# A change to a kernel

A Trainium2 kernel in raw Bass. Each change is traced through the code before it is run; then its result is given, and at the end why.

## The inputs

The reference program's inputs, by name, type and shape:

~~~text
x: float32 [12500, 16]
src: int32 [412500]
dst: int32 [412500]
edge_attr_8: float32 [412500, 8]
edge_weight1: float32 [412500, 1]
L0_gnn_edge_w: float32 [3, 8, 256]
L0_gnn_edge_b: float32 [3, 256]
L0_gnn_root_w: float32 [3, 16, 16]
L0_gnn_root_b: float32 [3, 16]
L0_gnn_bn_gamma: float32 [2, 16]
L0_gnn_bn_beta: float32 [2, 16]
L0_gnn_pred_w: float32 [16, 16]
L0_gnn_pred_b: float32 [16]
L1_gnn_W: float32 [16, 16]
L1_gnn_b: float32 [16]
~~~

## The kernel

This version passes the check below. Parts that the changes do not touch are left out, as marked.

~~~python
import numpy as np
import concourse.bass as bass
from concourse import mybir
from contextlib import ExitStack
F32, BF16, F16, I32 = mybir.dt.float32, mybir.dt.bfloat16, mybir.dt.float16, mybir.dt.int32
F32R = mybir.dt.float32r
ALU = mybir.AluOpType
ACT = mybir.ActivationFunctionType
AX = mybir.AxisListType
P = 128
N, D, EF, E, LAYERS = 12500, 16, 8, 412500, 3
FB = EF + 1
ROW = FB * D
ZONES = 4
NEAR = 25
NB = ZONES * NEAR
LANES = N // NB
DIGITS = P - LANES
NPAD = NB * P
T = 26
CHUNKS = 124
STREAM = T * CHUNKS
EPAD = P * STREAM
SLOTS = 2
GB = 5
GROUPS = NB // GB
CW = ROW + D
PER_BANK = 512 // CW
TP_CONV, TP_MAX = 11, 12
TP_KEYS = max(TP_CONV, TP_MAX)
TH = -(-TP_CONV // 2)
LOTS = ((0, TH), (TH, TP_CONV))
TRIO = 3
PIECES = [[(k, min(TRIO, b - a - k)) for k in range(0, b - a, TRIO)] for a, b in LOTS]
HALF = 64
DEEP = TRIO * D
LOT = HALF + DEEP
BANKS = 4
HEAD = 4
ROW_SLOTS = 5
W0, W1, W2 = 104, 64, 62
KEY_LOADS = 3
LOOK = 2 * GB
LOOKS = NB // LOOK
FOUND = GB * W2
PE_EDGES = TP_KEYS * P
FAR = 2.0 ** 90
BIG = 1.5e38
ROUND = 1.5 * 2.0 ** 23
LN_EPS = BN_EPS = 1e-5
# ... lines 51 to 55 left out
    def __init__(self, sem):
        self.sem, self.n = sem, 0
def build(nc, io):
    ctx = ExitStack()
    def sb(name, shape, dt=F32):
        return ctx.enter_context(nc.sbuf_tensor(name, shape, dt))
    def sem(name):
        return Count(ctx.enter_context(nc.semaphore(name)))
    def slots(make, name, *a):
        return [make(f"{name}{s}", *a) for s in range(SLOTS)]
    with ctx:
        conv_table = nc.dram_tensor("conv_table", (NPAD, ROW), F32, kind="Internal").ap()
        max_table = nc.dram_tensor("max_table", (NPAD, D), F32, kind="Internal").ap()
        scanned = nc.dram_tensor("scanned", (EPAD, D), F32, kind="Internal").ap()
        key_rows = nc.dram_tensor("key_rows", (1 + DIGITS, CHUNKS, PE_EDGES), F16, kind="Internal").ap()
# ... lines 71 to 73 left out
        scanned_rows = scanned.rearrange("(p t) c -> p (t c)", p=P)
        src = sb("src", [P, STREAM], I32)
        same = sb("same", [P, STREAM], BF16)
        same_first = sb("same_first", [P, CHUNKS])
        x = sb("x_res", [P, NB, D])
        h = sb("h", [P, NB, D])
        agg = sb("agg", [P, NB, D])
        root = sb("root", [P, NB, D])
        tmp = sb("tmp", [P, NB, D])
        ident = sb("ident", [P, P])
        ones = sb("ones", [P, P])
        lanes = sb("lanes", [P, P])
        conv_w = sb("conv_w", [GB * D + 1, GB * CW])
        lin_w = sb("lin_w", [GB * D + 1, 2, GB * D])
        gamma = sb("gamma", [P, LAYERS - 1, D])
        beta = sb("beta", [P, LAYERS - 1, D])
        ends_i = sb("ends_i", [P, NB], I32)
        rank = sb("rank", [P, 3, NB])
        rank_i = sb("rank_i", [P, NB], I32)
        node_id = sb("node_id", [P, NB])
        row_first = sb("row_first", [W0, 1])
        row_level = sb("row_level", [W0, LOOKS])
        digits = [sb(f"digits{k}", [W0, W1 + 1], BF16) for k in range(2)]
        edge_w = sb("edge_w", [LOT, TRIO * ROW])
        stat = sb("stat", [P, NB])
        stat2 = sb("stat2", [P, NB])
# ... lines 100 to 112 left out
        carry_hi = sb("carry_hi", [P, NB, D])
        idx = slots(sb, "idx", [P, T], I32)
        G = slots(sb, "gathered", [P, T, ROW])
        attr_pair = sb("attr_pair", [P, SLOTS * T * EF])
        attr = [attr_pair[:, s * T * EF:(s + 1) * T * EF].rearrange("p (t f) -> p t f", f=EF) for s in range(SLOTS)]
        attr1 = [attr_pair[:, s * T:(s + 1) * T] for s in range(SLOTS)]
        pe_attr = slots(sb, "pe_attr", [P, TP_CONV, FB])
        msg_flat = sb("msg", [P, 448])
        msg = msg_flat[:, 0:D * T].rearrange("p (d t) -> p d t", t=T)
        flags = slots(sb, "flags", [P, D, T], BF16)
        run_pair = sb("run_pair", [P, SLOTS, T, D])
        run = [run_pair[:, s, :, :] for s in range(SLOTS)]
        parts = [sb(f"part{k}", [P, ZONES * NEAR, D], F32R) for k in range(2)]
        zone_lane = sb("zone_lane", [P, ZONES])
        hot_line = sb("hot_line", [P, 2])
        key_pair = sb("key_pair", [P, SLOTS, PE_EDGES], F16)
        keys = [key_pair[:, s, :] for s in range(SLOTS)]
        apart = slots(sb, "apart", [P, PE_EDGES], F16)
        hot_key = slots(sb, "hot_key", [P, ZONES, PE_EDGES], F32R)
        xe = slots(sb, "xe", [P, 2 * LOT])
        xeT = sb("xeT", [LOT, P])
        dst = G[1][:, :, :].rearrange("p t c -> p (t c)")[:, 0:STREAM].bitcast(I32)
        pe_src, pe_tmp = (t[0:CHUNKS, :, :].rearrange("p b d -> p (b d)")[:, 0:PE_EDGES].bitcast(I32)
                          for t in (agg, tmp))
        hs = slots(sb, "hs", [P, GB * D + 1])
        hT = slots(sb, "hT", [GB * D + 1, P])
        rows = slots(sb, "rows", [P, GB, ROW])
        g_rows = G[1][:, 0:3 * GB, :]
        row_slots = rows + [g_rows[:, k * GB:(k + 1) * GB, :] for k in range(3)]
        g_words = [g[:, :, :].rearrange("p t c -> p (t c)").bitcast(I32) for g in G]
        run_words = run_pair[:, :, :, :].rearrange("p s t d -> p (s t d)").bitcast(I32)
        found_places = [g_words[0][:, k * FOUND:(k + 1) * FOUND] for k in range(12)]
        found_places += [run_words[:, k * FOUND:(k + 1) * FOUND] for k in range(2)]
        found_places += [msg_flat[:, 0:FOUND].bitcast(I32), g_words[1][:, STREAM:STREAM + FOUND]]
        TAIL = len(found_places)
        found_places += [g_words[1][:, STREAM - k * FOUND:STREAM - (k - 1) * FOUND] for k in range(1, 4)]
        found = [found_places[g % len(found_places)].rearrange("p (b w) -> p b w", w=W2) for g in range(GROUPS)]
        look_flat = key_pair[:, :, :].rearrange("p s e -> p (s e)").bitcast(I32)
# ... lines 151 to 154 left out
        pT = [ctx.enter_context(nc.psum_tensor(f"pT{s}", [P, 512], F32)) for s in range(SLOTS)]
        pY = [ctx.enter_context(nc.psum_tensor(f"pY{s}", [P, 3, 512], F32)) for s in range(SLOTS)]
        pE = pY[0]
        pA = pT[1]
        pG = [b[:, 0:NEAR * D] for b in (pY[0][:, 2, :], pY[1][:, 0, :], pY[1][:, 1, :], pY[1][:, 2, :])]
        s_first = sem("s_first")
        s_x = sem("s_x")
        s_dst = sem("s_dst")
        s_in = sem("s_in")
        s_w = sem("s_w")
        s_init = sem("s_init")
        s_free = slots(sem, "s_free")
        s_idx = slots(sem, "s_idx")
        s_run = slots(sem, "s_run")
        s_scan = slots(sem, "s_scan")
        s_flags = slots(sem, "s_flags")
        s_runfree = sem("s_runfree")
        s_step = sem("s_step")
# ... lines 173 to 180 left out
        s_tr = slots(sem, "s_tr")
        s_hT = slots(sem, "s_hT")
# ... lines 183 to 195 left out
        s_v = sem("s_v")
# ... lines 197 to 203 left out
        def on(engine):
            return programs[engine].append
        def gate(eng, who, s, value):
            eng.wait_ge(s.sem, value)
            if who == "pool":
                eng.sem_inc(tick[who].sem, 1)
        def bump(s, n=1):
            s.n += n
            return s.n
        first_loads = [(row_first, io["row_first"]), (rows_two, io["pieces"]), (counting, io["counting"]),
                       (node_id, io["node_id"])]
        node_loads = [(x, io["x"]), (ident, io["ident"]), (conv_w, io["conv_w"][0]), (root, io["digit_rows"])]
        dst_loads = [(dst, io["dst"])]
        loads = [(pe_src, io["pe_src"]), (src, io["src"]), (lanes, io["lanes"]),
                 (ones, io["real"]), (lin_w, io["lin_w"]), (gamma, io["gamma"]), (beta, io["beta"]),
                 (edge_i, io["borders"]), (zone_lane, io["zone_lane"]), (hot_line, io["hot_line"]),
                 (row_i, io["borders_row"]), (edge_w, io["edge_w"][0])]
        def sync_start(e):
            for lot, s in ((first_loads, s_first), (node_loads, s_x), (dst_loads, s_dst), (loads, s_in)):
                for tile, ap in lot:
                    e.dma_start(tile[tuple(slice(None) for _ in tile.shape)], ap).then_inc(s.sem, 16)
        on("sync")(sync_start)
        bump(s_in, 16 * len(loads))
        IN_ALL = s_in.n
        FIRST_ALL = bump(s_first, 16 * len(first_loads))
        NODE_ALL = bump(s_x, 16 * len(node_loads))
        DST_ALL = bump(s_dst, 16 * len(dst_loads))
        def step(e, ins):
            ins.then_inc(s_step.sem, 1)
            s_step.n += 1
            e.wait_ge(s_step.sem, s_step.n)
        def tt(e, out, a, b, op):
            return e.tensor_tensor(out, a, b, op)
        INIT_ALL = 2 + 4 * SLOTS
        def vector_start(e):
            for s in range(SLOTS):
                e.memset(hs[s][:, :], 1.0).then_inc(s_init.sem, 1)
                e.memset(scan[s][:, :, :], 0.0).then_inc(s_init.sem, 1)
                e.memset(pe_attr[s][:, :, :], 1.0).then_inc(s_init.sem, 1)
                e.memset(xe[s][:, :], 0.0).then_inc(s_init.sem, 1)
                e.sem_inc(s_free[s].sem, 1)
            e.memset(carry[:, D:D + 1], 1.0).then_inc(s_init.sem, 1)
            e.wait_ge(s_first.sem, FIRST_ALL)
            e.wait_ge(s_init.sem, INIT_ALL - 1)
        def vector_parts(e):
            e.wait_ge(s_x.sem, NODE_ALL)
            step(e, e.memset(parts[1][:, :, :].bitcast(F32), 0.0))
            step(e, e.tensor_copy(parts[0][:, :, :], root[:, :, :]))
        def whole_parts(e, out, of, by, middle):
            step(e, e.tensor_scalar(out, of, by, middle, ALU.mult, ALU.add))
            step(e, e.tensor_scalar(out, out, ROUND, None, ALU.add))
            step(e, e.tensor_scalar(out, out, ROUND, None, ALU.subtract))
        def vector_same(e):
            e.wait_ge(s_dst.sem, DST_ALL)
            step(e, e.memset(same[:, 0:1], 0.0))
            step(e, e.tensor_tensor(same[:, 1:STREAM], dst[:, 1:STREAM], dst[:, 0:STREAM - 1], ALU.is_equal))
            firsts = same[:, :].rearrange("p (c t) -> p c t", t=T)[:, :, 0]
            step(e, e.tensor_copy(same_first[:, :], firsts))
            e.memset(firsts, 0.0).then_inc(s_init.sem, 1)
        def vector_masks(e):
            e.wait_ge(s_in.sem, IN_ALL)
# ... lines 265 to 291 left out
        def masks_and_keys():
            on("vector")(vector_masks)
            v = s_v.n
            bump(s_v, 1 + DIGITS)
            def sync_keys(e):
                for k, (n, half) in enumerate(((0, apart[0]), (3, keys[1]), (1, apart[1]), (2, keys[0]))):
                    e.wait_ge(s_v.sem, v + k + 1)
                    e.dma_start(key_rows[n, :, :], half[0:CHUNKS, :]).then_inc(s_keys.sem, 16)
                e.wait_ge(s_keys.sem, 16 * (1 + DIGITS))
            on("sync")(sync_keys)
        def credits(name, engine, counts):
            def f(e):
                for c in counts:
                    e.sem_inc(c.sem, 1)
            on(engine)(f)
            for c in counts:
                c.n = 1
# ... lines 309 to 323 left out
        def spread(t):
            return t.unsqueeze(2).to_broadcast([P, NB, D])
# ... lines 326 to 330 left out
            def vec(e):
                step(e, e.tensor_reduce(stat[:, :], x[:, :, :], AX.X, ALU.add))
                step(e, e.tensor_scalar(stat[:, :], stat[:, :], 1.0 / D, None, ALU.mult))
                step(e, tt(e, h[:, :, :], x[:, :, :], spread(stat[:, :]), ALU.subtract))
                step(e, tt(e, tmp[:, :, :], h[:, :, :], h[:, :, :], ALU.mult))
                step(e, e.tensor_reduce(stat2[:, :], tmp[:, :, :], AX.X, ALU.add))
                e.tensor_scalar(stat2[:, :], stat2[:, :], 1.0 / D, LN_EPS, ALU.mult,
                                ALU.add).then_inc(s_v.sem, 1)
                e.wait_ge(s_a.sem, a0 + 1)
                step(e, e.reciprocal(stat2[:, :], stat[:, :]))
                step(e, tt(e, tmp[:, :, :], h[:, :, :], spread(stat2[:, :]), ALU.mult))
                step(e, e.tensor_scalar(h[:, :, :], tmp[:, :, :], 0.0, None, ALU.max))
            on("vector")(vec)
            def act(e):
                e.wait_ge(s_v.sem, v0)
                e.activation(stat[:, :], stat2[:, :], ACT.Sqrt).then_inc(s_a.sem, 1)
            on("scalar")(act)
            publish_h()
        def publish_h():
            bump(s_v)
            on("vector")(lambda e: e.memset(sink[:, :], 0.0).then_inc(s_v.sem, 1))
        def node_product(weights, width, evacuate, wait_weights=None):
            v_ready = s_v.n
            b = {k: [c.n for c in cs] for k, cs in
                 dict(hs=s_hs, tr=s_tr, hT=s_hT, mm=s_mm, rows=s_rows).items()}
            per_bank = 512 // width if width * GB > 512 else GB
            pieces = [(k, min(per_bank, GB - k)) for k in range(0, GB, per_bank)]
            it = GROUPS // SLOTS
            def act_stage(e, i, s):
                hf = h[:, :, :].rearrange("p b d -> p (b d)")
                e.copy(hs[s][:, 0:GB * D], hf[:, bass.ds((i * SLOTS + s) * GB * D, GB * D)]
                       ).then_inc(s_hs[s].sem, 1)
            def act_pair(e, i, more):
                for s in range(SLOTS):
                    gate(e, "act", s_tr[s], i + (b["tr"][s] + 1))
                    if more:
                        act_stage(e, i + 1, s)
                    gate(e, "act", s_mm[s], i + b["mm"][s])
                    e.copy(hT[s][:, :], pT[s][0:GB * D + 1, 0:P]).then_inc(s_hT[s].sem, 1)
            def act(e):
                e.wait_ge(s_v.sem, v_ready)
                for s in range(SLOTS):
                    e.wait_ge(s_tr[s].sem, b["tr"][s])
                    act_stage(e, 0, s)
                with e.Fori(0, it - 1) as i:
                    act_pair(e, i, True)
                act_pair(e, it - 1, False)
            on("scalar")(act)
            def pe_turn(e, i, s):
                gate(e, "pe", s_hs[s], i + (b["hs"][s] + 1))
                e.transpose(pT[s][0:GB * D + 1, 0:P], hs[s][:, :], ident[:, :]).then_inc(s_tr[s].sem, 1)
            def pe_pair(e, i, more):
                for s in range(SLOTS):
                    gate(e, "pe", s_hT[s], i + (b["hT"][s] + 1))
                    if more:
                        pe_turn(e, i + 1, s)
                    gate(e, "pe", s_rows[s], i + b["rows"][s])
                    for n, (k, m) in enumerate(pieces):
                        ins = e.matmul(pY[s][:, n, 0:m * width], hT[s][:, :],
                                       weights[:, k * width:(k + m) * width], start=True, stop=True)
                    ins.then_inc(s_mm[s].sem, 1)
            def pe(e):
                if wait_weights is not None:
                    e.wait_ge(wait_weights[0].sem, wait_weights[1])
                for s in range(SLOTS):
                    pe_turn(e, 0, s)
                with e.Fori(0, it - 1) as i:
                    pe_pair(e, i, True)
                pe_pair(e, it - 1, False)
            on("tensor")(pe)
            evacuate(pieces, it, b)
            for cs in (s_hs, s_tr, s_hT, s_mm, s_rows):
                for c in cs:
                    bump(c, it)
        def table_product(wait_weights):
            def evacuate(pieces, it, b):
                stored = [sem(f"s_store{len(programs['sync'])}_{r}") for r in range(ROW_SLOTS)]
                flat = root[:, :, :].rearrange("p b d -> p (b d)")
                def vec(e):
                    for g in range(GROUPS):
                        s, r = g % SLOTS, g % ROW_SLOTS
                        gate(e, "dve", s_mm[s], g // SLOTS + b["mm"][s] + 1)
                        if g >= ROW_SLOTS:
                            gate(e, "dve", stored[r], g // ROW_SLOTS * 16)
                        for n, (k, m) in enumerate(pieces):
                            ps = pY[s][:, n, 0:m * CW].rearrange("p (b c) -> p b c", c=CW)
                            e.tensor_copy(row_slots[r][:, k:k + m, :], ps[:, :, 0:ROW])
                            ins = e.tensor_copy(flat[:, g * (GB * D) + k * D:g * (GB * D) + (k + m) * D].rearrange(
                                "p (b d) -> p b d", d=D), ps[:, :, ROW:CW])
                        ins.then_inc(s_rows[s].sem, 1)
                on("vector")(vec)
                def sp(e):
                    for g in range(GROUPS):
                        s, r = g % SLOTS, g % ROW_SLOTS
                        gate(e, "sp", s_rows[s], g // SLOTS + b["rows"][s] + 1)
                        e.dma_start(conv_rows[:, g * GB:(g + 1) * GB, :], row_slots[r][:, :, :]
                                    ).then_inc(stored[r].sem, 16)
                    for r in range(ROW_SLOTS):
                        e.wait_ge(stored[r].sem, 16 * len(range(r, GROUPS, ROW_SLOTS)))
                    e.sem_inc(s_tab.sem, 1)
                on("sync")(sp)
                bump(s_tab)
            node_product(conv_w, CW, evacuate, wait_weights)
        def residual_product(weights):
            def evacuate(pieces, it, b):
                (k, m), = pieces
                flat = x[:, :, :].rearrange("p b d -> p (b d)")
                def vec(e):
                    with e.Fori(0, it) as i:
                        for s in range(SLOTS):
                            gate(e, "dve", s_mm[s], i + b["mm"][s] + 1)
                            there = flat[:, bass.ds((i * SLOTS + s) * GB * D, GB * D)]
                            e.tensor_tensor(there, there, pY[s][:, 0, 0:GB * D], ALU.add).then_inc(s_rows[s].sem, 1)
                on("vector")(vec)
            node_product(weights, D, evacuate)
        def pool_gather(name, table, width, steps, iters, ready):
            got = slots(sem, f"s_got_{name}")
            b_idx = [c.n for c in s_idx]
            def pool(e):
                for c, v in ready:
                    e.wait_ge(c.sem, v)
                with e.Fori(0, iters) as i:
                    for s in range(SLOTS):
                        gate(e, "pool", s_idx[s], i + (b_idx[s] + 1))
                        for t in range(steps):
                            e.indirect_dma_start(
                                out=G[s][:, t, 0:width], out_offset=None, in_=table[:, :],
                                in_offset=bass.IndirectOffsetOnAxis(ap=idx[s][:, t:t + 1], axis=0)
                            ).then_inc(got[s].sem, 16)
# ... lines 460 to 462 left out
            return got
        def node_gather(name, indices, table, width, ready, vec_group):
            b_free = [c.n for c in s_free]
            iters = GROUPS // SLOTS
            def act(e):
                e.wait_ge(s_ends.sem, 1)
                with e.Fori(0, iters) as i:
                    for s in range(SLOTS):
                        gate(e, "act", s_free[s], i + b_free[s])
                        e.copy(idx[s][:, 0:GB], indices[:, bass.ds((i * SLOTS + s) * GB, GB)]
                               ).then_inc(s_idx[s].sem, 1)
            on("scalar")(act)
            got = pool_gather(name, table, width, GB, iters, ready)
            def vec_pair(e, i, last):
                for s in range(SLOTS):
                    gate(e, "dve", got[s], (i + 1) * (16 * GB))
                    vec_group(e, i, s, last and s == SLOTS - 1)
            def vec(e):
                with e.Fori(0, iters - 1) as i:
                    vec_pair(e, i, False)
                vec_pair(e, iters - 1, True)
            on("vector")(vec)
        def load_keys(e, keyed, n):
            flat = key_pair[:, :, :].rearrange("p s e -> p (s e)")
            wide = P - 16
            for a, b in ((0, wide), (wide, LANES)):
                e.dma_start(flat[a:b, :], key_pairs[bass.ds(n, 1), :].to_broadcast([b - a, SLOTS * PE_EDGES])
                            ).then_inc(keyed.sem, 16)
            e.dma_start(flat[LANES:P, :], digit_pairs[:, bass.ds(n, 1), :].rearrange("k i c -> k (i c)")
                        ).then_inc(keyed.sem, 16)
        def hot_zones(e, n, s, zones, b_abs, tp):
            at = n * (2 * ZONES) + (b_abs + zones[0] * 2)
            cols = slice((TP_KEYS - tp) * P, PE_EDGES)
            gate(e, "act", s_abs, at)
            for k, z in enumerate(zones):
                e.activation(apart[k][:, cols], keys[s][:, cols], ACT.Abs, bias=zone_lane[:, z:z + 1]
                             ).then_inc(s_abs.sem, 1)
            gate(e, "act", s_abs, at + 2)
            for k, z in enumerate(zones):
                e.activation(hot_key[s][:, z, cols], apart[k][:, cols], ACT.Relu, bias=hot_line[:, 1:2],
                             scale=hot_line[:, 0:1]).then_inc(s_abs.sem, 1)
        def hots_begin(e, keyed, i, s, b_abs, tp):
            gate(e, "act", keyed, i * (16 * KEY_LOADS) + 16 * KEY_LOADS)
            hot_zones(e, i * SLOTS + s, s, (0, 1), b_abs, tp)
        def hots_end(e, i, s, b_abs, tp):
            hot_zones(e, i * SLOTS + s, s, (2, 3), b_abs, tp)
            gate(e, "act", s_abs, (i * SLOTS + s) * (2 * ZONES) + (b_abs + 2 * ZONES))
            e.sem_inc(s_hotk[s].sem, 1)
        def first_keys(name):
            keyed = sem(f"s_keyed_{name}")
            b_hotk = [c.n for c in s_hotk]
            def load(n):
                def sp(e):
                    if b_hotk[0] + n:
                        for s in range(SLOTS):
                            e.wait_ge(s_hotk[s].sem, b_hotk[s] + n)
                    load_keys(e, keyed, n)
                on("sync")(sp)
            load(0)
            return keyed, lambda: load(1)
        def first_hots(keyed, tp):
            b_gath, b_abs = s_gath.n, s_abs.n
            def act(e):
                if b_gath:
                    e.wait_ge(s_gath.sem, b_gath)
                for s in range(SLOTS):
                    hots_begin(e, keyed, 0, s, b_abs, tp)
                    hots_end(e, 0, s, b_abs, tp)
            on("scalar")(act)
        def edges(name, table, width, attr_dram, attr_width, ready, is_max, v_parts, keyed):
# ... lines 533 to 544 left out
            def after(c):
                i, s = c
                return (i, 1) if s == 0 else (i + 1, 0)
            def number(c):
                return c[0] * SLOTS + c[1]
            pair = SLOTS * T * attr_width
            def load_attr(e, i):
                e.dma_start(attr_pair[:, 0:pair], attr_dram[:, bass.ds(i * pair, pair)]).then_inc(loaded.sem, 16)
# ... lines 553 to 566 left out
            def sp(e):
                for s in range(SLOTS):
                    e.wait_ge(s_free[s].sem, b_free[s])
                load_attr(e, 0)
                with e.Fori(0, iters - 2) as i:
                    sp_body(e, i, True, True)
                sp_body(e, iters - 2, False, True)
                sp_body(e, iters - 1, False, False)
                e.sem_inc(s_tab.sem, 1)
            on("sync")(sp)
            bump(s_tab)
            def since_bank(j):
                if j >= BANKS:
                    return BANKS
                return tp + j - max(k for k in range(tp) if k % BANKS == j)
            def pe_step(e, c, j):
                i, s = c
                bank = j % BANKS
                at = (TP_KEYS - tp + j) * P
                gate(e, "pe", s_pick, number(c) * tp + (b_pick + j - since_bank(j) + 1))
                for z in range(ZONES):
                    for k, part in enumerate(parts):
                        ins = e.matmul(pG[bank], hot_key[s][:, z, at:at + P], part[:, z * NEAR:(z + 1) * NEAR, :],
                                       start=(z == 0 and k == 0), stop=(z == ZONES - 1 and k == 1))
                ins.then_inc(s_gath.sem, 1)
            def pe_turn(e, c, half):
                if is_max:
                    return
                a, b = LOTS[half]
                gate(e, "pe", s_pick, number(c) * tp + (b + b_pick))
                e.transpose(pT[0][0:LOT, 0:P], xe[c[1]][:, half * LOT:(half + 1) * LOT], ident[:, :]
                            ).then_inc(s_xt.sem, 1)
            def pe_product(e, c, half):
                if is_max:
                    return
                gate(e, "pe", s_xeT, number(c) * 2 + (half + 1 + b_xeT))
                gate(e, "pe", s_multiplied, number(c) * 2 + (half + b_mul))
                for q, (k, m) in enumerate(PIECES[half]):
                    rows_of = slice(q * HALF, q * HALF + DEEP)
                    e.matmul(pE[:, q, 0:m * ROW], xeT[rows_of, :], edge_w[rows_of, 0:m * ROW],
                             start=True, stop=True).then_inc(s_prod.sem, 1)
            def pe_hots(e, c):
                gate(e, "pe", s_hotk[c[1]], c[0] + (b_hotk[c[1]] + 1))
# ... lines 610 to 627 left out
            def pe(e):
                e.wait_ge(s_v.sem, v_parts)
                for s in range(SLOTS):
                    e.wait_ge(s_rows[s].sem, rows_taken[s])
                pe_hots(e, first)
                for j in range(HEAD):
                    pe_step(e, first, j)
                pe_body(e, first, (0, 1))
                with e.Fori(0, iters - 1) as i:
                    pe_body(e, (i, 1), (i + 1, 0))
                    pe_body(e, (i + 1, 0), (i + 1, 1))
                pe_body(e, last, None)
            on("tensor")(pe)
            def act_turn(e, c, half):
                if is_max:
                    return
                gate(e, "act", s_xt, number(c) * 2 + (half + 1 + b_xt))
                gate(e, "act", s_prod, number(c) * 4 + (2 * half + b_prod))
                e.copy(xeT[:, :], pT[0][0:LOT, 0:P]).then_inc(s_xeT.sem, 1)
            def act_factors(e, c):
                i, s = c
                gate(e, "act", loaded, i * 16 + 16)
                if is_max:
                    gate(e, "act", s_multiplied, number(c) + b_mul)
                    e.copy(pA[:, 0:T], attr1[s]).then_inc(s_factors.sem, 1)
                else:
                    gate(e, "act", s_multiplied, number(c) * 2 + (b_mul - 1))
                    e.copy(pe_attr[s][:, :, 0:EF], attr[s][:, tg:T, :]).then_inc(s_pe_factors.sem, 1)
                    gate(e, "act", s_multiplied, number(c) * 2 + b_mul)
                    e.copy(pA[:, 0:tg * EF], attr[s][:, 0:tg, :].rearrange("p t f -> p (t f)")
                           ).then_inc(s_factors.sem, 1)
            def act_flags(e, c):
                i, s = c
                gate(e, "act", s_scan[s], i + b_scan[s])
                e.copy(flags[s][:, :, :], same[:, bass.ds(number(c) * T, T)].unsqueeze(1).to_broadcast([P, D, T])
                       ).then_inc(s_flags[s].sem, 1)
            def act_store(e, c):
                i, s = c
                gate(e, "act", s_scan[s], i + (b_scan[s] + 1))
                gate(e, "act", s_runfree, i + b_rf)
                e.copy(run[s][:, :, :], scan[s][:, :, :].rearrange("p d t -> p t d")).then_inc(s_run[s].sem, 1)
            def act_body(e, c, c1, c3):
                act_turn(e, c1, 0)
                act_factors(e, c1)
                act_flags(e, c1)
                if c is not None:
                    act_store(e, c)
                if c3 is not None:
                    gate(e, "act", s_gath, number(c1) * tp + (tp + b_gath))
                    hots_begin(e, keyed, *c3, b_abs, tp)
                act_turn(e, c1, 1)
                if c3 is not None:
                    hots_end(e, *c3, b_abs, tp)
            def act(e):
                e.wait_ge(s_init.sem, INIT_ALL + is_max)
                act_body(e, None, (0, 0), (1, 0))
                act_body(e, (0, 0), (0, 1), (1, 1))
                with e.Fori(1, iters - 1) as i:
                    act_body(e, (i - 1, 1), (i, 0), (i + 1, 0))
                    act_body(e, (i, 0), (i, 1), (i + 1, 1))
                act_body(e, (iters - 2, 1), (iters - 1, 0), None)
                act_body(e, (iters - 1, 0), last, None)
                act_store(e, last)
            on("scalar")(act)
            def pick(e, c, j):
                i, s = c
                gate(e, "dve", s_gath, number(c) * tp + (b_gath + j + 1))
                at = j * D
                if not is_max:
                    half, k = divmod(j, TH)
                    at = half * LOT + k // TRIO * HALF + k % TRIO * D
                e.tensor_reduce(xe[s][:, at:at + D], pG[j % BANKS].rearrange("p (r d) -> p d r", d=D),
                                AX.X, ALU.max).then_inc(s_pick.sem, 1)
            MARKS = 3 if is_max else 4
            base = [0]
            def lot_product(e, c, half):
                i, s = c
                if half == 0:
                    gate(e, "dve", s_pe_factors, number(c) + (b_pefac + 1))
                gate(e, "dve", s_prod, number(c) * 4 + (2 * half + 2 + b_prod))
                g4 = G[s][:, :, :].rearrange("p t (d f) -> p t d f", f=FB)
                for q, (k, m) in enumerate(PIECES[half]):
                    at = LOTS[half][0] + k
                    ins = tt(e, g4[:, tg + at:tg + at + m, :, :],
                             pE[:, q, 0:m * ROW].rearrange("p (t d f) -> p t d f", d=D, f=FB),
                             pe_attr[s][:, at:at + m, :].unsqueeze(2).to_broadcast([P, m, D, FB]), ALU.mult)
                ins.then_inc(s_multiplied.sem, 1)
            def body(e, c, c1, c2, got):
# ... lines 716 to 719 left out
                def mark(ins):
                    ins.then_inc(s_step.sem, 1)
                    marks[0] += 1
                    return marks[0]
                def need(k):
                    gate(e, "dve", s_step, n * MARKS + (base[0] + k))
                def next_picks(*js):
                    for j in js:
                        if c1 is not None and j < tp:
                            pick(e, c1, j)
                def head_picks(*js):
                    for j in js:
                        if c2 is not None:
                            pick(e, c2, j)
                def pool_columns_read():
                    if c2 is not None:
                        indices(e, (i + 1, s))
                def first_row():
                    by, join = (ALU.add, ALU.max) if is_max else (ALU.mult, ALU.add)
                    return mark(e.scalar_tensor_tensor(msg[:, :, 0], scan[1 - s][:, :, T - 1],
                                                       same_first[:, bass.ds(n, 1)], msg[:, :, 0], by, join))
                def flat(t):
                    return t[:, :, :].rearrange("p d t -> p (d t)")
                def rows_of(a, b):
                    return msg[:, :, a:b].rearrange("p d t -> p t d")
# ... lines 745 to 762 left out
                    def total(a, b):
                        return mark(e.tensor_reduce(
                            rows_of(a, b), g[:, a:b, :].rearrange("p t (d f) -> p t d f", f=FB), AX.X, ALU.add))
# ... lines 766 to 785 left out
                e.tensor_tensor_scan(flat(scan[s]), flat(flags[s]), flat(msg), 0.0,
                                     ALU.add if is_max else ALU.mult,
                                     ALU.max if is_max else ALU.add).then_inc(s_scan[s].sem, 1)
                next_picks(7, 8)
                if not is_max and c1 is not None:
# ... lines 791 to 796 left out
            def indices(e, c):
                i, s = c
                return e.tensor_scalar(idx[s][:, 0:tg], src[:, bass.ds(number(c) * T, tg)],
                                       0.0, None, ALU.add).then_inc(s_idx[s].sem, 1)
# ... lines 801 to 831 left out
        def parts_of_h():
            v = bump(s_v)
            def vec(e):
                step(e, e.tensor_copy(parts[0][0:LANES, :, :], h[0:LANES, :, :]))
                step(e, tt(e, tmp[0:LANES, :, :], h[0:LANES, :, :], parts[0][0:LANES, :, :].bitcast(F32), ALU.subtract))
                e.tensor_copy(parts[1][0:LANES, :, :], tmp[0:LANES, :, :]).then_inc(s_v.sem, 1)
            on("vector")(vec)
            return v
        def hand_over_vec():
            v = bump(s_v)
            on("vector")(lambda e: e.memset(sink[:, :], 0.0).then_inc(s_v.sem, 1))
            return v
        def last_of(e, level, width, cols):
            r = rank[:, level, cols]
            step(e, e.tensor_scalar(r, r, -1.0, 0.0, ALU.add, ALU.max))
            if level:
                step(e, e.scalar_tensor_tensor(r, rank[:, level - 1, cols], float(width), r, ALU.mult, ALU.add))
        def compare(e, entries, nodes_of, out):
            shape = [P, GB, entries.shape[2]]
            hit = carry_hi[:, :, :].rearrange("p b d -> p (b d)")[:, 0:GB * shape[2]].rearrange(
                "p (b w) -> p b w", b=GB)
            step(e, tt(e, hit, entries, nodes_of.unsqueeze(2).to_broadcast(shape), ALU.is_le))
            step(e, e.tensor_reduce(out, hit, AX.X, ALU.add))
        look_banks = [pY[s][:, k, 0:GB * (W1 + 1)].rearrange("p (b w) -> p b w", w=W1 + 1)
                      for s in range(SLOTS) for k in range(2)]
        def look_digits(e):
            step(e, e.tensor_scalar(rows_high, rows_two, 7, 7, ALU.logical_shift_right, ALU.logical_shift_left))
            step(e, e.tensor_scalar(rows_low, rows_two, P - 1, None, ALU.bitwise_and))
            for part, half in zip(digits, (rows_high, rows_low)):
                tt(e, part[:, 0:W1], half[:, 0:W1], half[:, W1:2 * W1], ALU.subtract)
            e.memset(digits[0][:, W1:W1 + 1], 0.0)
            step(e, e.memset(digits[1][:, W1:W1 + 1], 1.0))
            for g in range(LOOKS):
                ins = e.tensor_scalar(row_level[:, g:g + 1], row_first[:, 0:1], -float(g * LOOK), None, ALU.add)
            step(e, ins)
        def look_ahead(e, g):
            if g >= 2:
                e.wait_ge(s_look.sem, g - 1)
            e.tensor_scalar(ahead[g % 2], counting, row_level[:, g:g + 1], None, ALU.is_ge).then_inc(s_ahead.sem, 1)
        def look_product(e, g):
            e.wait_ge(s_ahead.sem, g + 1)
            if g >= 2:
                e.wait_ge(s_ranked.sem, g - 1)
            for b in range(LOOK):
                bank, at = look_banks[g % 2 * 2 + b // GB], b % GB
                for k, part in enumerate(digits):
                    ins = e.matmul(bank[:, at, :], ahead[g % 2][:, b * P:(b + 1) * P], part[:, :],
                                   start=(k == 0), stop=(k == 1))
            ins.then_inc(s_look.sem, 1)
        def look_rank(e, g):
            e.wait_ge(s_look.sem, g + 1)
            for k in range(2):
                bank, cols = look_banks[g % 2 * 2 + k], slice(g * LOOK + k * GB, g * LOOK + (k + 1) * GB)
                compare(e, bank[:, :, 0:W1], node_id[:, cols], rank[:, 1, cols])
                step(e, e.tensor_copy(rank[:, 0, cols], bank[:, :, W1]))
            cols = slice(g * LOOK, (g + 1) * LOOK)
            last_of(e, 0, None, cols)
            last_of(e, 1, W1, cols)
            e.tensor_copy(rank_i[:, cols], rank[:, 1, cols]).then_inc(s_ranked.sem, 1)
        def look_group(*groups):
            def vec(e):
                for g in groups:
                    if g == 0:
                        look_ahead(e, 0)
                    if g + 1 < LOOKS:
                        look_ahead(e, g + 1)
                    look_rank(e, g)
            on("vector")(vec)
            def pe(e):
                for g in groups:
                    look_product(e, g)
            on("tensor")(pe)
# ... lines 904 to 918 left out
        def look_ends(groups):
            def vec(e):
                for g in groups:
                    cols = slice(g * GB, (g + 1) * GB)
                    e.wait_ge(s_found[g].sem, 16 * GB)
                    compare(e, found[g], node_id[:, cols], rank[:, 2, cols])
                    e.sem_inc(s_compared.sem, 1)
                if groups[-1] == GROUPS - 1:
                    last_of(e, 2, W2, slice(0, NB))
                    e.tensor_copy(ends_i[:, :], rank[:, 2, :]).then_inc(s_ends.sem, 1)
            on("vector")(vec)
        def nodes(name, is_max, normed=False):
# ... lines 931 to 958 left out
            def pe(e):
                e.wait_ge(s_v.sem, v0 + 1)
                e.transpose(pT[0][0:D, 0:P], state[:, :], ident[:, :]).then_inc(s_p.sem, 1)
                e.wait_ge(s_v.sem, v0 + 2)
                e.transpose(pT[1][:, 0:D], carry_row[:, :], ident[0:D, 0:D]).then_inc(s_p.sem, 1)
                e.wait_ge(s_v.sem, v0 + 3)
                for s in range(SLOTS):
# ... lines 966 to 995 left out
            def group_of(t, i, s):
                flat = t[:, :, :].rearrange("p b d -> p (b d)")
                return flat[:, bass.ds((i * SLOTS + s) * GB * D, GB * D)].rearrange("p (b d) -> p b d", d=D)
            def chunk(e, i, s, last):
                tt(e, group_of(whole, i, s), G[s][:, 0:GB, 0:D], group_of(joined, i, s), by
                   ).then_inc(s_free[s].sem, 1)
                if normed:
                    gate(e, "dve", s_free[s], i + (taken[s] + 1))
                    e.tensor_reduce(sums[:, bass.ds((i * SLOTS + s) * D, D)],
                                    group_of(agg, i, s).rearrange("p b d -> p d b"), AX.X, ALU.add
                                    ).then_inc(s_sums.sem, 1)
# ... lines 1007 to 1010 left out
            def vec_all(e):
                for s in range(SLOTS):
                    e.wait_ge(s_free[s].sem, done[s])
                if normed:
                    e.wait_ge(s_sums.sem, b_sums + GROUPS)
            on("vector")(vec_all)
        def batch_norm(layer):
            p0, v0, a0 = s_p.n, s_v.n, s_a.n
            bump(s_p, 2)
# ... lines 1020 to 1022 left out
            def over_blocks(t):
                return t.unsqueeze(1).to_broadcast([P, NB, D])
            def vec(e):
# ... lines 1026 to 1033 left out
                e.wait_ge(s_p.sem, p0 + 2)
                e.tensor_scalar(bn[:, 1, :], pT[0][:, 0:D], 1.0 / N, BN_EPS, ALU.mult, ALU.add
                                ).then_inc(s_v.sem, 1)
                e.wait_ge(s_a.sem, a0 + 1)
                step(e, e.reciprocal(bn[:, 3, :], bn[:, 2, :]))
                step(e, tt(e, bn[:, 3, :], bn[:, 3, :], gamma[:, layer, :], ALU.mult))
                step(e, tt(e, tmp[:, :, :], agg[:, :, :], over_blocks(bn[:, 3, :]), ALU.mult))
                step(e, tt(e, tmp[:, :, :], tmp[:, :, :], over_blocks(beta[:, layer, :]), ALU.add))
                step(e, e.tensor_scalar(h[:, :, :], tmp[:, :, :], 0.0, None, ALU.max))
            on("vector")(vec)
            def pe(e):
                for k in range(2):
                    e.wait_ge(s_v.sem, v0 + 1 + k)
                    e.matmul(pT[0][:, 0:D], ones[:, :], bn[:, 0, :], start=True, stop=True
                             ).then_inc(s_p.sem, 1)
            on("tensor")(pe)
            def act(e):
                e.wait_ge(s_v.sem, v0 + 3)
                e.activation(bn[:, 2, :], bn[:, 1, :], ACT.Sqrt).then_inc(s_a.sem, 1)
            on("scalar")(act)
            publish_h()
        on("vector")(look_digits)
        look_gathers()
        look_group(0, 1)
        on("vector")(vector_parts)
        norm_relu()
        for layer in range(LAYERS):
            if layer == 0:
                look_group(2)
            v_parts = parts_of_h()
            if layer == 0:
                on("vector")(vector_same)
                on("vector")(lambda e: e.sem_inc(s_cleared.sem, 1))
                look_group(*range(3, LOOKS))
                masks_and_keys()
                look_ends(range(0, 8))
                keyed, second_keys = first_keys("conv0")
            table_product((s_w, s_w.n) if layer else (s_x, NODE_ALL))
            if layer == 0:
                look_ends(range(8, GROUPS))
                second_keys()
                first_hots(keyed, TP_CONV)
            edges(f"conv{layer}", conv_table, ROW, io["attr"], EF, [(s_tab, s_tab.n)], False,
                  v_parts, keyed)
            if layer < LAYERS - 1:
                def load_w(e, prod=s_prod.n, nxt=layer + 1):
                    e.wait_ge(s_prod.sem, prod)
                    e.dma_start(conv_w[:, :], io["conv_w"][nxt]).then_inc(s_w.sem, 16)
                    e.dma_start(edge_w[:, :], io["edge_w"][nxt]).then_inc(s_w.sem, 16)
                on("sync")(load_w)
                bump(s_w, 32)
            keyed, second_keys = first_keys(f"after{layer}")
            second_keys()
            nodes(f"end{layer}", False, layer < LAYERS - 1)
            first_hots(keyed, TP_CONV if layer < LAYERS - 1 else TP_MAX)
            if layer < LAYERS - 1:
                batch_norm(layer)
            else:
                def last_relu(e):
                    step(e, e.tensor_scalar(h[:, :, :], agg[:, :, :], 0.0, None, ALU.max))
                on("vector")(last_relu)
                publish_h()
        residual_product(lin_w[:, 0, :])
        all_rows = [c.n for c in s_rows]
        def order_x(e):
            for s in range(SLOTS):
                e.wait_ge(s_rows[s].sem, all_rows[s])
        on("vector")(order_x)
        norm_relu()
        h_ready = s_v.n
        v_parts = parts_of_h()
        max_stored = sem("s_max_table")
        def store_h(e):
            e.wait_ge(s_v.sem, h_ready)
            e.dma_start(max_table.rearrange("(p b) c -> p b c", p=P), h[:, :, :]).then_inc(max_stored.sem, 16)
        on("sync")(store_h)
        def to_max(e):
            e.tensor_scalar(same_first[:, :], same_first[:, :], BIG, -BIG, ALU.mult, ALU.add)
            step(e, e.tensor_scalar(same[:, :], same[:, :], BIG, -BIG, ALU.mult, ALU.add))
            e.sem_inc(s_init.sem, 1)
# ... lines 1114 to 1116 left out
        publish_h()
        residual_product(lin_w[:, 1, :])
        done = [c.n for c in s_rows]
        def write_out(e):
            for s in range(SLOTS):
                e.wait_ge(s_rows[s].sem, done[s])
            e.dma_start(io["out"], x[:, :, :]).then_inc(s_out.sem, 16)
            e.wait_ge(s_out.sem, 16)
        on("sync")(write_out)
        block = ctx.enter_context(nc.Block())
        def attach(decorate, name):
            @decorate
            def _(e):
                for f in programs[name]:
                    f(e)
        attach(block.sync, "sync")
        attach(block.gpsimd, "gpsimd")
        attach(block.scalar, "scalar")
        attach(block.vector, "vector")
        attach(block.tensor, "tensor")
def kernel(**inputs):
    import concourse.bacc as _bacc
    from concourse.bass_utils import run_bass_kernel_spmd as _run
    def streams(a, fill):
        a = np.asarray(a).reshape(E, -1)
        out = np.full((EPAD, a.shape[1]), fill, a.dtype)
        out[:E] = a
        return out.reshape(P, -1)
    def diagonal(n, blocks, width, bias):
        out = np.zeros((n * D + 1, n * width), np.float32)
        for b in range(n):
            out[b * D:(b + 1) * D, b * width:(b + 1) * width] = blocks
            out[n * D, b * width:(b + 1) * width] = bias
        return out
    f = {k: np.asarray(v) for k, v in inputs.items()}
    dst = streams(f["dst"], NPAD - 1)
    first, last = dst[:, 0], dst[:, -1]
    none = np.full(1, -1, dst.dtype)
    prev_last, prev_first = np.concatenate([none, last[:-1]]), np.concatenate([none, first[:-1]])
    next_first = np.concatenate([first[1:], none])
    x = np.zeros((NPAD, D), np.float32)
    x[:N] = f["x"]
    conv_w, edge_w = [], []
    for layer in range(LAYERS):
        ew = f["L0_gnn_edge_w"][layer].reshape(EF, D, D).transpose(1, 2, 0)
        eb = f["L0_gnn_edge_b"][layer].reshape(D, D, 1)
        rows = np.concatenate([ew, eb], axis=2).reshape(D, ROW)
        block = np.concatenate([rows, f["L0_gnn_root_w"][layer]], axis=1)
        bias = np.concatenate([np.zeros(ROW, np.float32), f["L0_gnn_root_b"][layer]])
        conv_w.append(diagonal(GB, block, CW, bias))
        trio = diagonal(TRIO, block[:, :ROW], ROW, bias[:ROW])[:-1]
        edge_w.append(np.concatenate([trio, np.zeros((HALF - DEEP, TRIO * ROW), np.float32), trio]))
    lin_w = np.stack([diagonal(GB, f["L0_gnn_pred_w"], D, f["L0_gnn_pred_b"]),
                      diagonal(GB, f["L1_gnn_W"].T, D, f["L1_gnn_b"])], axis=1)
    order = np.arange(P)
    real = order < LANES
    near = np.arange(NEAR)
    digit_rows = np.zeros((P, ZONES, NEAR, D), np.float32)
    for k, digit in enumerate((near % ZONES, near // ZONES % ZONES, near // ZONES ** 2)):
        digit_rows[LANES + k] = -(digit == np.arange(ZONES)[:, None])[:, :, None].astype(np.float32)
    digit_rows = digit_rows.reshape(P, NB, D)
    pieces = dst.reshape(-1)[::W2].reshape(W0, W1)
    arrays = {
        "src": streams(f["src"], 0), "dst": dst, "attr": streams(f["edge_attr_8"], 0),
        "weight": streams(f["edge_weight1"], 0),
        "x": x.reshape(P, NB, D),
        "ident": np.eye(P, dtype=np.float32),
        "node_id": np.arange(NPAD, dtype=np.float32).reshape(P, NB),
        "row_first": np.concatenate([np.zeros(1, dst.dtype), dst.reshape(-1)[W1 * W2::W1 * W2]]
                                    ).astype(np.float32)[:, None],
        "pieces": np.concatenate([pieces, np.concatenate([np.zeros((1, W1), pieces.dtype), pieces[:-1]])], axis=1),
        "counting": np.broadcast_to((NB * order + np.arange(LOOK)[:, None]).reshape(-1).astype(np.float32),
                                    (W0, LOOK * P)),
        "edge_w": np.stack(edge_w),
        "zone_lane": -(np.where(real, ZONES * order, 0)[:, None] + np.arange(ZONES)).astype(np.float32),
        "hot_line": np.where(real[:, None], [[-1.0, 1.0]], [[FAR, 0.0]]).astype(np.float32),
        "digit_rows": digit_rows,
        "pe_src": streams(f["src"], 0).reshape(P, CHUNKS, T)[:, :, T - TP_KEYS:].transpose(1, 2, 0).reshape(
            CHUNKS, PE_EDGES),
        "lanes": np.broadcast_to(order.astype(np.float32), (P, P)),
        "real": np.broadcast_to(real.astype(np.float32)[:, None], (P, P)),
        "lin_w": lin_w, "conv_w": np.stack(conv_w),
        "gamma": np.broadcast_to(f["L0_gnn_bn_gamma"], (P, LAYERS - 1, D)),
        "beta": np.broadcast_to(f["L0_gnn_bn_beta"], (P, LAYERS - 1, D)),
# ... lines 1201 to 1205 left out
    io = {k[3:]: nc.dram_tensor(k, v.shape, mybir.dt.from_np(v.dtype), kind="ExternalInput").ap()
          for k, v in arrays.items()}
    io["out"] = nc.dram_tensor("out", (P, NB, D), F32, kind="ExternalOutput").ap()
# ... lines 1209 to 1212 left out
~~~

## The check

Each version is built for the chip and then run in the instruction-level simulator with its race detector on. The run must end, and the outputs must be finite and agree with the reference within bounds. A version can fail by a data race, a semaphore race, a deadlock, NaN or inf, wrong values, a read of memory that it has not written, or a refusal by the build. The simulator fills memory that was never written with NaN and refuses most reads of bytes that still belong to an earlier tile. The race detector takes semaphore waits and drains, with what follows from them, as order. Queue order serves between TensorE's matmuls and transposes, except in the row-tile case below; on another engine it does not order a compute instruction's write after an earlier compute instruction's read, whatever the distance. It also counts as data races, when nothing orders them, two engines on one PSUM bank and 32-partition quadrant, reads included; two matmuls from different row tiles of one tiling mode into one bank and quadrant; and two Pool instructions in which different Q7 cores both read or both write the same 16 partitions, the cores being counted from each operand's start partition. A wait on an engine's compute instruction covers its earlier compute instructions. Most reads of SBUF or PSUM bytes last written under another tensor's name are refused, padding included.

## Change 1, to the kernel above

~~~diff
--- before.py
+++ after.py
@@ -83,8 +83,8 @@
         ident = sb("ident", [P, P])
         ones = sb("ones", [P, P])
         lanes = sb("lanes", [P, P])
-        conv_w = sb("conv_w", [GB * D + 1, GB * CW])
-        lin_w = sb("lin_w", [GB * D + 1, 2, GB * D])
+        conv_w = sb("conv_w", [P, GB * CW])
+        lin_w = sb("lin_w", [P, 2, GB * D])
         gamma = sb("gamma", [P, LAYERS - 1, D])
         beta = sb("beta", [P, LAYERS - 1, D])
         ends_i = sb("ends_i", [P, NB], I32)
@@ -134,8 +134,8 @@
         dst = G[1][:, :, :].rearrange("p t c -> p (t c)")[:, 0:STREAM].bitcast(I32)
         pe_src, pe_tmp = (t[0:CHUNKS, :, :].rearrange("p b d -> p (b d)")[:, 0:PE_EDGES].bitcast(I32)
                           for t in (agg, tmp))
-        hs = slots(sb, "hs", [P, GB * D + 1])
-        hT = slots(sb, "hT", [GB * D + 1, P])
+        hs = slots(sb, "hs", [P, P])
+        hT = slots(sb, "hT", [P, P])
         rows = slots(sb, "rows", [P, GB, ROW])
         g_rows = G[1][:, 0:3 * GB, :]
         row_slots = rows + [g_rows[:, k * GB:(k + 1) * GB, :] for k in range(3)]
@@ -234,10 +234,11 @@
             e.wait_ge(s_step.sem, s_step.n)
         def tt(e, out, a, b, op):
             return e.tensor_tensor(out, a, b, op)
-        INIT_ALL = 2 + 4 * SLOTS
+        INIT_ALL = 2 + 5 * SLOTS
         def vector_start(e):
             for s in range(SLOTS):
-                e.memset(hs[s][:, :], 1.0).then_inc(s_init.sem, 1)
+                e.memset(hs[s][:, 0:GB * D + 1], 1.0).then_inc(s_init.sem, 1)
+                e.memset(hs[s][:, GB * D + 1:P], 0.0).then_inc(s_init.sem, 1)
                 e.memset(scan[s][:, :, :], 0.0).then_inc(s_init.sem, 1)
                 e.memset(pe_attr[s][:, :, :], 1.0).then_inc(s_init.sem, 1)
                 e.memset(xe[s][:, :], 0.0).then_inc(s_init.sem, 1)
@@ -349,8 +350,8 @@
         def publish_h():
             bump(s_v)
             on("vector")(lambda e: e.memset(sink[:, :], 0.0).then_inc(s_v.sem, 1))
-        def node_product(weights, width, evacuate, wait_weights=None):
-            v_ready = s_v.n
+        def node_product(weights, width, evacuate, wait_weights=None, h_ready=None):
+            v_ready = s_v.n if h_ready is None else h_ready
             b = {k: [c.n for c in cs] for k, cs in
                  dict(hs=s_hs, tr=s_tr, hT=s_hT, mm=s_mm, rows=s_rows).items()}
             per_bank = 512 // width if width * GB > 512 else GB
@@ -366,7 +367,7 @@
                     if more:
                         act_stage(e, i + 1, s)
                     gate(e, "act", s_mm[s], i + b["mm"][s])
-                    e.copy(hT[s][:, :], pT[s][0:GB * D + 1, 0:P]).then_inc(s_hT[s].sem, 1)
+                    e.copy(hT[s][:, :], pT[s][:, 0:P]).then_inc(s_hT[s].sem, 1)
             def act(e):
                 e.wait_ge(s_v.sem, v_ready)
                 for s in range(SLOTS):
@@ -378,7 +379,7 @@
             on("scalar")(act)
             def pe_turn(e, i, s):
                 gate(e, "pe", s_hs[s], i + (b["hs"][s] + 1))
-                e.transpose(pT[s][0:GB * D + 1, 0:P], hs[s][:, :], ident[:, :]).then_inc(s_tr[s].sem, 1)
+                e.transpose(pT[s][:, 0:P], hs[s][:, :], ident[:, :]).then_inc(s_tr[s].sem, 1)
             def pe_pair(e, i, more):
                 for s in range(SLOTS):
                     gate(e, "pe", s_hT[s], i + (b["hT"][s] + 1))
@@ -402,7 +403,7 @@
             for cs in (s_hs, s_tr, s_hT, s_mm, s_rows):
                 for c in cs:
                     bump(c, it)
-        def table_product(wait_weights):
+        def table_product(wait_weights, h_ready):
             def evacuate(pieces, it, b):
                 stored = [sem(f"s_store{len(programs['sync'])}_{r}") for r in range(ROW_SLOTS)]
                 flat = root[:, :, :].rearrange("p b d -> p (b d)")
@@ -430,7 +431,7 @@
                     e.sem_inc(s_tab.sem, 1)
                 on("sync")(sp)
                 bump(s_tab)
-            node_product(conv_w, CW, evacuate, wait_weights)
+            node_product(conv_w, CW, evacuate, wait_weights, h_ready)
         def residual_product(weights):
             def evacuate(pieces, it, b):
                 (k, m), = pieces
@@ -1060,6 +1061,7 @@
         for layer in range(LAYERS):
             if layer == 0:
                 look_group(2)
+            h_ready = s_v.n
             v_parts = parts_of_h()
             if layer == 0:
                 on("vector")(vector_same)
@@ -1068,7 +1070,7 @@
                 masks_and_keys()
                 look_ends(range(0, 8))
                 keyed, second_keys = first_keys("conv0")
-            table_product((s_w, s_w.n) if layer else (s_x, NODE_ALL))
+            table_product((s_w, s_w.n) if layer else (s_x, NODE_ALL), h_ready)
             if layer == 0:
                 look_ends(range(8, GROUPS))
                 second_keys()
@@ -1142,8 +1144,8 @@
         out = np.full((EPAD, a.shape[1]), fill, a.dtype)
         out[:E] = a
         return out.reshape(P, -1)
-    def diagonal(n, blocks, width, bias):
-        out = np.zeros((n * D + 1, n * width), np.float32)
+    def diagonal(n, blocks, width, bias, deep=P):
+        out = np.zeros((deep, n * width), np.float32)
         for b in range(n):
             out[b * D:(b + 1) * D, b * width:(b + 1) * width] = blocks
             out[n * D, b * width:(b + 1) * width] = bias
@@ -1164,7 +1166,7 @@
         block = np.concatenate([rows, f["L0_gnn_root_w"][layer]], axis=1)
         bias = np.concatenate([np.zeros(ROW, np.float32), f["L0_gnn_root_b"][layer]])
         conv_w.append(diagonal(GB, block, CW, bias))
-        trio = diagonal(TRIO, block[:, :ROW], ROW, bias[:ROW])[:-1]
+        trio = diagonal(TRIO, block[:, :ROW], ROW, bias[:ROW], DEEP + 1)[:-1]
         edge_w.append(np.concatenate([trio, np.zeros((HALF - DEEP, TRIO * ROW), np.float32), trio]))
     lin_w = np.stack([diagonal(GB, f["L0_gnn_pred_w"], D, f["L0_gnn_pred_b"]),
                       diagonal(GB, f["L1_gnn_W"].T, D, f["L1_gnn_b"])], axis=1)
~~~

### Trace

1. Hunks in order.
 - `conv_w`, `lin_w`: 81 partitions become 128, same bytes per partition.
 - `hs`: [128, 81] becomes [128, 128]. `hT`: 81 rows become 128.
 - `INIT_ALL`: 2+4·2=10 becomes 2+5·2=12, and the memset of `hs` is split in two (columns 0:81 and 81:128).
 - `node_product` takes `h_ready`, which replaces `s_v.n` as ACT's first wait.
 - The `hT` copy and the transpose cover all 128 partitions of `pT[s]`.
 - `table_product` passes `h_ready` on. In the layer loop `h_ready = s_v.n` is taken before `parts_of_h()`.
 - Host side: `diagonal` gets `deep=P`, and the edge trio uses `DEEP + 1`.

2. Shapes and space. `conv_w` on the host is (3, 128, 800) and each load fills [128, 800]. `lin_w` stacks to (128, 2, 80), which matches the tile. The trio is 49 rows with its bias in row 48, then `[:-1]` leaves 48. 48+16+48 = 112 = LOT, so `edge_w` is unchanged. The two `hs` tensors grow by 2·47·4 = 376 bytes per partition in all; `hT`, `conv_w` and `lin_w` add nothing, because bytes are reserved on all partitions anyway. This is small.

3. Is any new operand byte unwritten? `hs` columns 81:128 get 0.0 and column 80 gets 1.0. ACT rewrites only 0:80. The transpose is [128,128] into [128,128] with `ident` [128,128], so `pT[s]` rows 81..127 are zero and `hT` rows 81..127 are zero. Weight rows 81..127 are zeros from `np.zeros((deep, ...))`. The added products are 0·0, so values stay right and K=128 is legal. Widths in `pY` are 480 and 320 fp32, each inside a bank.

4. Semaphore count. Per slot `s_init` gets 5, so 10, plus 1 for `carry` makes 11. `vector_start` waits for `INIT_ALL - 1` = 11, which is exact. `vector_same` makes 12, and the edges wait for `INIT_ALL + is_max` = 12. `to_max` makes 13 for the max stage. The counts agree.

5. The transpose now also writes quadrant 3 of `pT[s]`. Before each rewrite, `pe_turn(i+1)` stands behind `s_hT[s] >= i + b + 1`, which is the ACT read of the same slot. Within the loop the order covers all four quadrants.

6. Which waits leave with the old `v_ready`? In layer 0 the old value was taken after `parts_of_h` (+1) and `masks_and_keys` (`bump(s_v, 1 + DIGITS)`, +4). `vector_masks` stands on the Vector queue after `look_group(*range(3, LOOKS))`. So ACT's first `hs` copy, and through it all of PE's table work, came after every `look_rank`. The new value is the one `publish_h` of `norm_relu` gave; `look_group(2)` bumps nothing on `s_v`.

7. Is `h` itself safe? Its last write is in `step(...)`, a completion wait, and the `sink` memset then raises `s_v`. `parts_of_h` only reads `h` and writes `parts` and `tmp`. ACT reads `h` and writes `hs`, whose memsets were waited for in `vector_start`. ACT's reads against Vector's reads in SBUF need no order.

8. Is `pY` safe in layer 0? `look_banks` is `pY[s][:, k, 0:GB*(W1+1)]` for s, k in 0..1. LOOKS = 100//10 = 10. Even groups use `pY[0]` banks 0 and 1, odd groups `pY[1]` banks 0 and 1.
 - Group 0: PE waits `s_ahead >= 1` and writes `pY[0]`; Vector waits `s_look >= 1` and reads it, then raises `s_ranked`.
 - Group 5: PE waits `s_ranked >= 4`, so group 3's reads of `pY[1]` are done.
 - Group 9: PE waits `s_ahead >= 10` and `s_ranked >= 8`, so groups 0..7 are read. Vector issued `look_ahead(e, 9)` before `look_rank(e, 8)`, hence group 8's rank work may still be running.

9. PE's next program after group 9 is the `pe` of `node_product`. It waits `s_x >= NODE_ALL`, long met. `pe_turn(0, s)` waits for `s_hs[s]`, which ACT can now raise right after `norm_relu`, several look groups earlier. ACT then takes `s_tr`, and `s_mm` at `0 + b`, copies `hT[0]` and raises `s_hT[0]`.
 PE then does `gate(e, "pe", s_rows[s], i + b["rows"][s])` with i=0, that is the value before any evacuation of this product, and issues `e.matmul(pY[s][:, n, 0:m * width], ...)`: 480 columns into `pY[0]` bank 0, 320 into bank 1.

10. Does another path order this matmul after `look_rank(8)`? The chain behind it holds `s_ahead >= 10`, `s_ranked >= 8`, `s_x >= NODE_ALL`, `s_v >= h_ready`, `s_hs`, `s_tr`, the starting value of `s_mm`, `s_hT` and the starting value of `s_rows`. None follows group 8's reads `compare(e, bank[:, :, 0:W1], ...)` and `tensor_copy(rank[:, 0, cols], bank[:, :, W1])`. Should `s_rows` start with a credit, that increment comes from a helper before the look program, so it cannot cover group 8.
 For s=1 the first trip writes `pY[1]` banks 0 and 1, while `look_rank(9)` reads them after `s_look >= 10`; again nothing orders the two. This is both an overwrite of unread counts and two engines on one bank and quadrant. The Trainium skill's PSUM page says the chip does not arbitrate such a meeting and reports a collision.

11. Could left-out lines delay ACT? `look_gathers` is partly unseen, but it stands before `norm_relu`. An ACT wait there on the late groups would stop the Sqrt that Vector needs before it reaches those groups. `norm_relu`'s unseen lines likewise come earlier. `vector_masks` is a Vector program and no longer stands behind any wait of ACT here.

12. Correction on reach: from the second trip `s_rows` needs Vector's evacuation, which follows all look groups and the masks on that queue. So only trip 0 of both slots is exposed, with four banks.

13. Layers 1 and 2: earlier `pY` readers end before `batch_norm` publishes `h`, and `parts_of_h` touches no PSUM. `residual_product` keeps the default `s_v.n`. The evacuation to `root` and to `G[1]` stays on Vector, after `dst` is used.

14. Weighing. Padding, counts and host shapes close. The earlier start in layer 0 removes the only order between `look_rank(8)` and `look_rank(9)` reading `pY` and PE's first table matmuls. The missing order holds on every schedule. Wrong ranks could follow, but the race is met first. The forecast is a data race on PSUM.

Verdict before the run: it fails with a data race (chance of passing: 5 in 100).

### Result

The version failed with a data race.

~~~text
PsumBankConflict: PSUM bank conflict (core 0): PE WRITE(pY0) and the earlier DVE READ(pY0) both use PSUM bank 2, partitions 0-31, and nothing orders them: the earlier instruction is DVE instruction #139 and engine PE is only synchronized with DVE instructions through #136.
Prior Instruction I-3180 : DVE TensorCopy wait:S[s_step]>=93 out=[dt.float32@rank_set+80:[[300, 128], [1, 5]]] in=[dt.float32@pY0_set+64:[[1536, 128], [65, 5]]]  update:S[s_step]++1
Current Instruction I-5685 :  PE Matmult wait:S[s_rows0]>=R[PE_tmp_5677] out=[dt.float32@pY0_set:[[1536, 128], [1, 480]]] in=[dt.float32@conv_w_set:[[800, 128], [1, 480]], dt.float32@hT0_set:[[128, 128], [1, 128]]] start_tensor_calc=True stop_tensor_calc=True tile_size=(128, 128) tile_position=(0, 0) 
~~~

## Trying a fix

Steps 9 and 10 found this: DVE #139, reading `pY0_set+64` into `rank_set+80`, is group 8's first `tensor_copy`; #136 is `look_ahead(e, 9)`. The new `h_ready` removed the order. PE must await all ten `s_ranked` increments, covering `pY[1]` also, while ACT starts early.

~~~diff
--- before.py
+++ after.py
@@ -1068,4 +1068,5 @@
                 on("vector")(lambda e: e.sem_inc(s_cleared.sem, 1))
                 look_group(*range(3, LOOKS))
+                on("tensor")(lambda e: e.wait_ge(s_ranked.sem, LOOKS))
                 masks_and_keys()
                 look_ends(range(0, 8))
~~~

The tenth `s_ranked` increment comes from `look_rank(9)`, behind every Vector read of both `pY` slots, so the first-trip matmuls of both slots are ordered. No count changes. Group 9's product is already queued before the wait, so Vector can finish and no deadlock follows. PE still need not wait for `vector_masks`. The remaining risk is a second race of the early start in left-out lines, such as an unseen PSUM use in the masks; that seems unlikely. Chance of passing: 86 in 100.

The patched version passed the check.

The patched version passed, so nothing else in the earlier start failed the check; it was not run on a chip. The patch cures the fault. That PE need not wait for `vector_masks` holds for the matmuls of the first trip only: by step 12, the later ones wait on `s_rows` for an evacuation that stands behind the masks on the Vector queue. The wait also holds back PE's first two transposes, which touch no looking bank, until `look_rank(9)` ends; a wait just before the first matmul would spare them. The forecast's "that seems unlikely" was a guess at left-out lines, which this run bears out.

## Why change 1 failed

The rule comes from the check: two engines on one PSUM bank and partition quadrant need an order. Before the change, the four increments of `vector_masks` in `v_ready` stood on the Vector queue behind the stepped reads of every `look_rank`, and protected these banks. On a chip, by the Trainium skill's PSUM page, a TensorE write meeting a VectorE read there raises an error and corrupts the read.

The trace in hindsight. The forecast was right, and by the real cause. Steps 8 to 10 decided it and hold: `s_ranked >= 8` leaves `look_rank(8)` uncovered, and no later wait before the first table matmul makes up for it.

Step 11 rested partly on left-out lines of `norm_relu` and `vector_masks`, and on `look_gathers`, which it calls partly unseen although its whole body is left out. The message settles its doubt: no unseen wait ordered PE behind the read. The second pair in step 10, `pY[1]` against `look_rank(9)`, is not named by the message. The patched version orders it too, since PE waits for the increment of `look_rank(9)`.

To carry over. When a consumer's semaphore target is lowered so that it starts earlier, list every other buffer and PSUM bank which the old, higher count also protected. Check the last accesses to each of them against the first new ones. An order is needed where either writes, and between two engines on one PSUM bank and partition quadrant even where both read.
